# Two half-weighted top-2 expert layers around self-attention, with pre-normalisation

A Trainium2 kernel in raw Bass, and a series of changes to it. Each change is traced through the code, then its result is given.

The kernel runs two mixture-of-experts half-steps with an attention step between them, keeping the residual rows in `x` in SBUF. For each layer `f`, VectorE normalises rows and picks the top two experts, TensorE counts ranks and builds the token list, and Pool gathers rows from `xn_dram` and scatters results to `z_dram`. The expert loop runs over `NS` tiles: TensorE transposes and multiplies, ScalarE and VectorE split the transposed rows into `xt_hi` and `xt_lo`, VectorE adds the bias and ScalarE applies ReLU. Each engine has its own queue in the block, and counted semaphores such as `const_made`, `tp_copied`, `xt_made` and `sent_made` order the writes and reads of the shared buffers.

## The inputs

The reference program's inputs, by name, type and shape:

~~~text
L0_attn_x: float32 [4, 256, 512]
L0_attn_Wqkv: float32 [512, 384]
L0_attn_bqkv: float32 [384]
L0_attn_Wo: float32 [128, 512]
L0_attn_bo: float32 [512]
L0_ffn_W_gate: float32 [512, 8]
L0_ffn_b_gate: float32 [8]
L0_ffn_W_e: float32 [8, 512, 512]
L0_ffn_b_e: float32 [8, 512]
~~~

## The kernel

This version passes the check below. Parts that the changes do not touch are left out, as marked.

~~~python
from contextlib import ExitStack
import concourse.bass as bass
from concourse import mybir
P = 128
ALU = mybir.AluOpType
ACT = mybir.ActivationFunctionType
F32 = mybir.dt.float32
F32R = mybir.dt.float32r
BF16 = mybir.dt.bfloat16
I32 = mybir.dt.int32
U32 = mybir.dt.uint32
AX_X = mybir.AxisListType.X
EPS = 1e-5
TOP_K = 2
def macaron_kernel(nc, x_in, w_qkv, b_qkv, w_o, b_o, w_gate, b_gate, w_e, b_e, out):
    B, S, H = x_in.shape
    E, _, HO = w_e.shape
    D = w_o.shape[0]
    T = B * S
    NT = T // P
    NC = H // P
    TB = S // P
    J = NT * TOP_K
    JB = TB * TOP_K
    NS = T * TOP_K // P + E - 1
    WE = NC * H
    SCALE = float(D) ** -0.5
    HALF_MEAN = 0.5 / TOP_K
    NO_PAIR = 2 * TOP_K * T
# ... lines 30 to 33 left out
    with ExitStack() as ctx:
        def sb(name, shape, dt=F32, at=ctx):
            return at.enter_context(nc.sbuf_tensor(name, shape, dt))
        def psum(name, shape):
            return ctx.enter_context(nc.psum_tensor(name, shape, F32))
        def sem(name):
            return ctx.enter_context(nc.semaphore(name))
        xn_dram = [nc.dram_tensor(f"xn_dram{f}", [T, H], F32, kind="Internal") for f in range(2)]
        z_dram = [nc.dram_tensor(f"z_dram{f}", [TOP_K * T, H], F32, kind="Internal") for f in range(2)]
        XN = 4
        XG = 3
        YB = 3
        ZB = 2
        MR = 8
# ... lines 48 to 61 left out
        bqk = sb("bqk", [P, 2])
        stats = sb("stats", [P, MR, 6])
        mv = sb("mv", [P, MR, 2])
        var_eps = sb("var_eps", [P, MR])
        rstd = sb("rstd", [P, MR])
        neg_half = sb("neg_half", [P, TB])
        logit_t = sb("logit_t", [E, S])
        top = sb("top", [P, TB, 8])
        topi = sb("topi", [P, TB, 8], U32)
        topf = sb("topf", [P, TB, TOP_K])
        onehot = sb("onehot", [P, NT, TOP_K, E], BF16)
        ident = sb("ident", [P, P])
        before = sb("before", [P, P], BF16)
        ones = sb("ones", [P, P], BF16)
        iota_e = sb("iota_e", [P, E])
        iota_r = sb("iota_r", [P, P], BF16)
        iota_t = sb("iota_t", [P, NS])
        thresh = sb("thresh", [P, E, NT])
        part_id = sb("part_id", [P, 1])
# ... lines 81 to 133 left out
        def z_slot(f, i):
            if f == 0 or i < ZB:
                return z_rows[:, i % ZB, :, :]
            return z_mid[:, i - ZB, :, :] if i < ZB + 2 else z_last[:, i - ZB - 2, :, :]
# ... lines 138 to 144 left out
        y_ps = [y0_ps, qk_ps]
        be_ps = [y0_ps, qk_ps, v_ps, sp_ps]
        gate_ps = g_ps[0:E, 0:S]
        logit_ps = g_ps[:, S:S + TB * E].rearrange("p (t e) -> p t e", e=E)
        rank = rk_ps[:, 0:(NT + 1) * E].rearrange("p (t e) -> p t e", e=E)
        list_ps = g_ps[:, 0:2 * NS].rearrange("p (a t) -> p a t", a=2)
        PE_CONSTS = 3
        CONSTS = 12 + YB
        ATT_LOADS = 5
        x_in_sem = [sem(f"x_loaded{b}") for b in range(B)]
        gate_in = sem("gate_weights_loaded")
        be_in = sem("be_loaded")
        raw_in = [sem(f"raw_loaded{n}") for n in range(2 * E)]
        att_in = sem("attention_weights_loaded")
        const_made = sem("const_made")
        const_step = sem("const_step")
        be_done = sem("be_done")
# ... lines 162 to 212 left out
        out_stored = sem("out_stored")
        def of(kind, b):
            return [(kind, i) for i in range(TB * b, TB * (b + 1))]
        tp_uses = [u for b in range(B) for u in of("g0", b)] + [("exp0", t) for t in range(NS)]
# ... lines 217 to 225 left out
        def xn_slot(n):
            return n if n < NT else n % XN
        def xn_at(n):
            s = xn_slot(n)
            return xn[:, s, :] if s < XN else xn_more[:, s - XN, :]
        def last_in_slot(n):
            return next((m for m in range(n - 1, -1, -1) if xn_slot(m) == xn_slot(n)), None)
        def stores_from(s, upto):
            return sum(1 for n in range(upto) if xn_slot(n) == s and norms[n][0] != "att")
        SUM_END = [3, 5, 7]
        MARK_AT = 13
        WARM_SPLIT = 6
        WARM_ATT = 14
        WARM = [14, 10]
        AHEAD = 5
        DVE_HALVES = [1, 3, 5, 7, 12, 13, 14, 15]
        POOL_HALVES = [n for n in range(2 * E) if n not in DVE_HALVES]
        BE_ACT = [E - 2, E - 1]
        def half(w, n):
            return w[:, n * (WE // 2):(n + 1) * (WE // 2)]
        def split_lo(eng, n, done):
            eng.wait_ge(hi_made, n + 1)
            eng.tensor_tensor(half(wlo, n), half(raw, n), half(whi, n).bitcast(F32),
                              ALU.subtract).then_inc(done, 1)
        HEAD, STEP = 2, 6
        LOOPS = (NS - 1 - HEAD) // STEP
        REST = HEAD + LOOPS * STEP
        def slot_uses(ring, s):
            return sum(1 for t in range(NS) if t % ring == s)
        block = ctx.enter_context(nc.Block())
        @block.sync
        def _(sp):
# ... lines 258 to 271 left out
            sp.dma_start(bqk[:], b_qkv[0:2 * D].rearrange("(j d) -> d j", j=2),
                         allow_slow_non_contiguous=True).then_inc(att_in, 16)
            sp.dma_start(bv_bc[:], b_qkv[2 * D:3 * D].partition_broadcast(P)).then_inc(att_in, 16)
            sp.dma_start(bo_bc[:], b_o.partition_broadcast(P)).then_inc(att_in, 16)
            def wait_scatters(f):
                sp.wait_ge(sent_made, f + 1)
                counts = [sp.value_load(sent[0:1, s:s + 1], min_val=16 * (T * TOP_K // P // YB),
                                        max_val=16 * 2 * NS) for s in range(YB)]
                for s in range(YB):
                    sp.wait_ge(scattered[s], counts[s])
            def load_z(f, i):
                ring = (ZB, NT)[f]
                if f == 0 and i >= ZB:
                    sp.wait_ge(x_ffn, i - ZB + 1)
                if f and i == ZB + 2:
                    sp.wait_ge(tp_full, len(tp_uses))
# ... lines 288 to 303 left out
            for i in range(NT):
                sp.wait_ge(x_ffn, NT + i + 1)
                sp.dma_start(out_rows[i * P:(i + 1) * P, :], x[:, i, :]).then_inc(out_stored, 16)
            for s in range(YB):
                sp.wait_ge(scattered[s], 16 * 2 * slot_uses(YB, s))
            sp.wait_ge(out_stored, 16 * NT)
        @block.gpsimd
        def _(pool):
            steps = [0]
            def link(ins):
                steps[0] += 1
                ins.then_inc(const_step, 1)
                pool.wait_ge(const_step, steps[0])
            pool.memset(ones_row[:], 1.0).then_inc(const_made, 1)
            link(pool.memset(ident[:], 0.0))
            pool.affine_select(out=ident[:], in_=ident[:], compare_op=ALU.not_equal, fill=1.0, base=0,
                               pattern=[[-1, P]], channel_multiplier=1).then_inc(const_made, 1)
            link(pool.memset(ones[:], 1.0))
            pool.affine_select(out=before[:], in_=ones[:], compare_op=ALU.is_gt, fill=0.0, base=0,
                               pattern=[[1, P]], channel_multiplier=-1).then_inc(const_made, 1)
            pool.memset(neg_half[:], -0.5).then_inc(const_made, 1)
            pool.iota(iota_e[:], pattern=[[1, E]], base=0, channel_multiplier=0,
                      allow_small_or_imprecise_dtypes=True).then_inc(const_made, 1)
            pool.iota(iota_r[:], pattern=[[1, P]], base=0, channel_multiplier=0,
                      allow_small_or_imprecise_dtypes=True).then_inc(const_made, 1)
            pool.iota(iota_t[:], pattern=[[1, NS]], base=0, channel_multiplier=0,
                      allow_small_or_imprecise_dtypes=True).then_inc(const_made, 1)
            pool.iota(thresh[:], pattern=[[0, E], [P, NT]], base=0, channel_multiplier=0,
                      allow_small_or_imprecise_dtypes=True).then_inc(const_made, 1)
            pool.iota(part_id[:], pattern=[[0, 1]], base=0, channel_multiplier=1,
                      allow_small_or_imprecise_dtypes=True).then_inc(const_made, 1)
            pool.iota(place_id[:].rearrange("p (t k) -> p t k", k=TOP_K), pattern=[[P, NT], [T, TOP_K]],
                      base=-NO_PAIR, channel_multiplier=0,
                      allow_small_or_imprecise_dtypes=True).then_inc(const_made, 1)
            pool.memset(zeros_e[:], 0.0).then_inc(const_made, 1)
            for s in range(YB):
                pool.memset(sent_all[:, s:s + 1], 16.0 * slot_uses(YB, s)).then_inc(const_made, 1)
            pool.iota(slot_tiles[:], pattern=[[1, YB], [YB, -(-NS // YB)]], base=0, channel_multiplier=0,
                      allow_small_or_imprecise_dtypes=True).then_inc(const_made, 1)
            pool.wait_ge(const_made, CONSTS)
            def deviations(kind, b):
                n = norm_no[(kind, TB * b)]
                s = n % MR
                pool.wait_ge(var_made, n // TB + 1)
                if n >= MR:
                    pool.wait_ge(xn_made, n - MR + TB)
                pool.tensor_tensor(rstd[:, s:s + TB], var_eps[:, s:s + TB], neg_half[:], ALU.pow
                                   ).then_inc(rstd_made, 1)
            def gather(f, t):
                if t >= XG:
                    pool.wait_ge(tp_full, use_no[(f"exp{f}", t - XG)] + 1)
                pool.indirect_dma_start(
                    out=xg[:, t % XG, :], out_offset=None, in_=xn_dram[f][:, :],
                    in_offset=bass.IndirectOffsetOnAxis(ap=tok[:, t:t + 1], axis=0)
                ).then_inc(gathered[t % XG], 16)
            def scatter(f, t):
                pool.wait_ge(yrow_made, f * NS + t + 1)
                pool.indirect_dma_start(
                    out=z_dram[f][:, :], out_offset=bass.IndirectOffsetOnAxis(ap=place[:, t:t + 1], axis=0),
                    in_=yrow[:, t % YB, :], in_offset=None, bounds_check=TOP_K * T - 1, oob_is_err=False
                ).then_inc(scattered[t % YB], 16)
            def experts(f):
                pool.wait_ge(tok_made, f + 1)
                for s in range(NT):
                    pool.wait_ge(xn_stored[s], 16 * stores_from(s, len(norms) if f else NT))
                for t in range(XG + 1):
                    gather(f, t)
                for t in range(NS):
                    if t + XG + 1 < NS:
                        gather(f, t + XG + 1)
                    scatter(f, t)
            def sum_z(f, i):
                if f:
                    pool.wait_ge(z_in[1][i], 16)
                else:
                    pool.wait_ge(z_in[0][i % ZB], 16 * (i // ZB))
                z = z_slot(f, i)
                pool.tensor_tensor(z[:, 0, :], z[:, 0, :], z[:, 1, :], ALU.add).then_inc(z_summed, 1)
            def add_bo(b):
                for i in range(TB * b, TB * (b + 1)):
                    pool.wait_ge(xn_made, norm_no[("att", i)] + 1)
                    pool.tensor_tensor(x[:, i, :], x[:, i, :], bo_bc[:], ALU.add).then_inc(bo_added, 1)
            def attention_input(b):
                for i in range(TB * b, TB * (b + 1)):
                    sum_z(0, i)
                deviations("att", b)
# ... lines 390 to 413 left out
        def _(act):
            act.dma_start(be_bc[0:1, :], b_e.rearrange("(a e) h -> a (e h)", a=1)).then_inc(be_in, 16)
            act.dma_start(wg[:], w_gate.rearrange("(c p) e -> p c e", p=P)).then_inc(gate_in, 16)
            act.dma_start(bg[:], b_gate.rearrange("(e a) -> e a", a=1),
                          allow_slow_non_contiguous=True).then_inc(gate_in, 16)
            def split_hi(n):
                act.wait_ge(raw_in[n], 16)
                act.activation(half(whi, n), half(raw, n), ACT.Copy).then_inc(hi_made, 1)
            def store_xn(f, i):
                m = norm_no[(f"g{f}", i)]
                act.wait_ge(xn_made, m + 1)
                act.dma_start(xn_dram[f][i * P:(i + 1) * P, :], xn_at(m)
                              ).then_inc(xn_stored[xn_slot(m)], 16)
            def copy_gate(f, b):
                for i in range(TB * b, TB * (b + 1)):
# ... lines 429 to 433 left out
                    act.activation(xt_gate[:, :, (i % TB) * P:(i % TB + 1) * P],
                                   tp_ps[n % 2][:].rearrange("p (c t) -> p c t", c=NC),
                                   ACT.Copy).then_inc(tp_copied, 1)
            def copy_logits(f, b):
                m = f * B + b
                act.wait_ge(gate_done, m + 1)
                if m:
                    act.wait_ge(logit_done, m)
                act.activation(logit_t[:], gate_ps, ACT.Identity, bias=bg[:]).then_inc(gate_copied, 1)
            def copy_att(b):
                for i in range(TB * b, TB * (b + 1)):
                    n = use_no[("att", i)]
                    if b:
                        act.wait_ge(v_done, b)
                    act.wait_ge(tp_full, n + 1)
                    act.activation(xt_att[:, :, (i % TB) * P:(i % TB + 1) * P],
                                   tp_ps[n % 2][:].rearrange("p (c t) -> p c t", c=NC),
                                   ACT.Copy).then_inc(tp_copied, 1)
            def mark_partition(f):
                act.wait_ge(in_tile_made, f + 1)
                act.activation(mark[:, 0, :, :], in_tile[:], ACT.Identity, scale=part_id[:]
                               ).then_inc(mark_made, 1)
            def experts(f):
                n0 = use_no[(f"exp{f}", 0)]
                def hi_rows(t, full, done):
                    act.wait_ge(tp_full, full)
                    if done is not None:
                        act.wait_ge(exp_done, done)
                    act.activation(xt_hi[:, t % 2, :], tp_ps[(n0 + t) % 2][:], ACT.Copy
                                   ).then_inc(tp_copied, 1)
                def relu(t, made, sent):
                    act.wait_ge(ypre_made, made)
                    if sent is not None:
                        act.wait_ge(scattered[t % YB], sent)
                    act.activation(yrow[:, t % YB, :], ypre[:, t % 2, :], ACT.Relu,
                                   scale=HALF_MEAN).then_inc(yrow_made, 1)
                def sent(t):
                    return 16 * (f * slot_uses(YB, t % YB) + t // YB)
                def tile(t):
                    if t + 1 < NS:
                        hi_rows(t + 1, n0 + t + 2, f * NS + t or None)
                    relu(t, f * NS + t + 1, sent(t) or None)
                hi_rows(0, n0 + 1, None)
                for t in range(HEAD + STEP):
                    tile(t)
                with act.Fori(1, LOOPS) as r:
                    for j in range(STEP):
                        t = HEAD + j
                        hi_rows(t + 1, r * STEP + (n0 + t + 2), r * STEP + (f * NS + t))
                        relu(t, r * STEP + (f * NS + t + 1), r * (16 * STEP // YB) + sent(t))
                for t in range(REST, NS):
                    tile(t)
            def copy_qk(b):
                act.wait_ge(qk_done, b + 1)
                if b:
                    act.wait_ge(score_done, b)
                for j in range(2):
                    act.activation(qk[:, j, :], qk_ps[:, j * S:(j + 1) * S], ACT.Identity,
                                   bias=bqk[:, j:j + 1]).then_inc(qk_copied, 1)
# ... lines 493 to 522 left out
            for b in range(B):
                if b + 1 < B:
                    copy_att(b + 1)
                if b == 0:
                    for s in range(YB):
                        act.wait_ge(scattered[s], 16 * slot_uses(YB, s))
                softmax(b)
                if b >= 2:
# ... lines 531 to 548 left out
        def _(pe):
            def warm_up(n, bank=rk_ps):
                for _ in range(n):
                    pe.matmul(bank[:], ones[:], ones[:].unsqueeze(1).broadcast_to([P, 4, P]),
                              start=True, stop=True)
            def broadcast_be(e):
                if e >= len(be_ps):
                    pe.wait_ge(be_copied, e - len(be_ps) + 1)
                pe.matmul(be_ps[e % len(be_ps)][:], ones_row[:], be_bc[0:1, e * H:(e + 1) * H],
                          start=True, stop=True).then_inc(be_done, 1)
            def transpose_xn(kind, b):
                for i in range(TB * b, TB * (b + 1)):
                    n, m = use_no[(kind, i)], norm_no[(kind, i)]
                    pe.wait_ge(xn_made, m + 1)
                    if n >= 2:
                        if n - 2 in exp_uses:
                            pe.wait_ge(xt_made, exp_uses[n - 2] + 1)
                        else:
                            pe.wait_ge(tp_copied, n - 1)
                    for c in range(NC):
                        last = pe.transpose(tp_ps[n % 2][:, c * P:(c + 1) * P],
# ... lines 570 to 572 left out
            def gate(f, b):
                pe.wait_ge(tp_copied, use_no[(f"g{f}", TB * (b + 1) - 1)] + 1)
                if f * B + b:
                    pe.wait_ge(logit_read, f * B + b)
                for c in range(NC):
                    last = pe.matmul(gate_ps, wg[:, c, :], xt_gate[:, c, :],
                                     start=(c == 0), stop=(c == NC - 1))
                last.then_inc(gate_done, 1)
            def transpose_logits(f, b):
                pe.wait_ge(gate_copied, f * B + b + 1)
                for i in range(TB):
                    last = pe.transpose(logit_ps[:, i, :], logit_t[:, i * P:(i + 1) * P], ident[0:E, 0:E])
                last.then_inc(logit_done, 1)
# ... lines 586 to 600 left out
            def token_list(f):
                pe.wait_ge(mark_made, 2 * (f + 1))
                for j in range(J):
                    if j % JB == 0:
                        pe.wait_ge(row_hot_made, (f * J + j) // JB + 1)
                    last = pe.matmul(list_ps, row_hot[:, j, :], mark[:, :, j, :],
                                     start=(j == 0), stop=(j == J - 1))
                last.then_inc(list_done, 1)
                warm_up(WARM[f])
            def experts(f):
                n0 = use_no[(f"exp{f}", 0)]
                def transposes(t, landed, free_sem, free):
                    pe.wait_ge(gathered[t % XG], landed)
                    pe.wait_ge(free_sem, free)
                    for c in range(NC):
                        last = pe.transpose(tp_ps[(n0 + t) % 2][:, c * P:(c + 1) * P],
                                            xg[:, t % XG, c * P:(c + 1) * P], ident[:])
                    last.then_inc(tp_full, 1)
                def product(t, tile_no, copied, made, read):
                    e = pe.value_load(eid[0:1, bass.ds(tile_no, 1)], min_val=0, max_val=E - 1)
                    pe.wait_ge(tp_copied, copied)
                    if read is not None:
                        pe.wait_ge(ypre_made, read)
                    n = 0
                    for rows, w in ((xt_hi, whi), (xt_hi, wlo), (xt_lo, whi)):
                        if rows is xt_lo:
                            pe.wait_ge(xt_made, made)
                        for c in range(NC):
                            last = pe.matmul(y_ps[t % 2][:], rows[:, t % 2, c * P:(c + 1) * P],
                                             w[:, bass.ds(e * WE + c * H, H)],
                                             start=(n == 0), stop=(n == 3 * NC - 1))
                            n += 1
                    last.then_inc(exp_done, 1)
                def landed(t):
                    return 16 * (f * slot_uses(XG, t % XG) + t // XG + 1)
                def tile(t):
                    if t + 1 < NS:
                        if t:
                            transposes(t + 1, landed(t + 1), xt_made, f * NS + t)
                        else:
                            transposes(t + 1, landed(t + 1), tp_copied, n0)
                    product(t, t, n0 + t + 1, f * NS + t + 1, f * NS + t - 1 if f or t >= 2 else None)
                transposes(0, landed(0), tp_copied, n0 - 1)
                pe.wait_ge(eid_made, f + 1)
                if f == 0:
                    warm_up(WARM_SPLIT)
                    pe.wait_ge(lo_made_dve, len(DVE_HALVES))
                    pe.wait_ge(lo_made_pool, len(POOL_HALVES))
                    pe.wait_ge(be_copied, E - len(BE_ACT))
                    pe.wait_ge(be_copied_act, len(BE_ACT))
                for t in range(HEAD):
                    tile(t)
                with pe.Fori(0, LOOPS) as r:
                    for j in range(STEP):
                        t = HEAD + j
                        transposes(t + 1, r * (16 * STEP // XG) + landed(t + 1), xt_made,
                                   r * STEP + (f * NS + t))
                        product(t, r * STEP + t, r * STEP + (n0 + t + 1), r * STEP + (f * NS + t + 1),
                                r * STEP + (f * NS + t - 1))
                for t in range(REST, NS):
                    tile(t)
            def project_qk(b):
                pe.wait_ge(tp_copied, use_no[("att", TB * (b + 1) - 1)] + 1)
                if b:
                    pe.wait_ge(qk_copied, 2 * b)
                else:
                    pe.wait_ge(ypre_made, NS)
                if b >= 2:
                    pe.wait_ge(x_att, TB * (b - 1))
                for j in range(2):
                    for c in range(NC):
                        last = pe.matmul(qk_ps[:, j * S:(j + 1) * S], wqkv[:, c, j * D:(j + 1) * D],
                                         xt_att[:, c, :], start=(c == 0), stop=(c == NC - 1))
                last.then_inc(qk_done, 1)
            def project_v(b):
                if b:
                    pe.wait_ge(v_made, b)
                for i in range(TB):
                    for c in range(NC):
                        last = pe.matmul(v_ps[:, i * D:(i + 1) * D], xt_att[:, c, i * P:(i + 1) * P],
                                         wqkv[:, c, 2 * D:3 * D], start=(c == 0), stop=(c == NC - 1))
                last.then_inc(v_done, 1)
            def scores(b):
                pe.wait_ge(qk_copied, 2 * (b + 1))
                if b:
                    pe.wait_ge(ot_copied, b)
                for q in range(TB):
                    last = pe.matmul(sp_ps[:, q * S:(q + 1) * S], qk[:, 0, q * P:(q + 1) * P],
                                     qk[:, 1, :], start=True, stop=True)
                last.then_inc(score_done, 1)
            def transpose_prob(b):
                pe.wait_ge(prob_made, TB * (b + 1))
                for k in range(TB):
                    for q in range(TB):
                        last = pe.transpose(sp_ps[:, k * S + q * P:k * S + (q + 1) * P],
                                            prob[:, q, k * P:(k + 1) * P], ident[:])
                last.then_inc(pt_done, 1)
            def mix_v(b):
                pe.wait_ge(pt_copied, b + 1)
                pe.wait_ge(v_made, b + 1)
                for k in range(TB):
                    last = pe.matmul(sp_ps[:, 0:S], v_ring[b % 2][:, k, :], pt[:, k, :],
                                     start=(k == 0), stop=(k == TB - 1))
                last.then_inc(ot_done, 1)
            def project_out(b):
                pe.wait_ge(ot_copied, b + 1)
                pe.wait_ge(qk_copied, 2 * min(b + 2, B))
                if b:
                    pe.wait_ge(x_att, TB * b)
                for q in range(TB):
                    pe.matmul(y_ps[q][:], ot[:, q * P:(q + 1) * P], wo[:], start=True, stop=True
                              ).then_inc(wo_done, 1)
            pe.wait_ge(const_made, PE_CONSTS)
            warm_up(6)
            pe.wait_ge(be_in, 16)
            biases = list(range(E))
            for _ in range(2):
                broadcast_be(biases.pop(0))
            for b in range(B):
# ... lines 720 to 771 left out
        def _(dve):
            steps = [0]
            def step(ins):
                steps[0] += 1
                ins.then_inc(dve_step, 1)
                return steps[0]
            def link(ins):
                dve.wait_ge(dve_step, step(ins))
            def copy_be(e):
                dve.wait_ge(be_done, e + 1)
                dve.tensor_copy(be_bc[:, e * H:(e + 1) * H], be_ps[e % len(be_ps)][:]).then_inc(be_copied, 1)
            def moments(kind, b):
                n = norm_no[(kind, TB * b)]
                s = n % MR
                read = []
                for i in range(TB):
                    if (kind, b) == ("att", 0):
                        add_z(0, i)
                        dve.wait_ge(x_ffn, i + 1)
                    read.append(step(dve.bn_stats(stats[:, s + i, :], x[:, TB * b + i, :])))
                for i in range(TB):
                    dve.wait_ge(dve_step, read[i])
                    last = step(dve.bn_aggr(mv[:, s + i, :], stats[:, s + i, :]))
                dve.wait_ge(dve_step, last)
                if n >= MR:
                    dve.wait_ge(rstd_made, (n - MR) // TB + 1)
                dve.tensor_scalar(var_eps[:, s:s + TB], mv[:, s:s + TB, 1], EPS, None,
                                  ALU.add).then_inc(var_made, 1)
            def normalise(kind, b):
                for i in range(TB * b, TB * (b + 1)):
                    n = norm_no[(kind, i)]
# ... lines 803 to 808 left out
                    dve.tensor_scalar(xn_at(n), x[:, i, :], mv[:, s, 0:1], rstd[:, s:s + 1],
                                      ALU.subtract, ALU.mult).then_inc(xn_made, 1)
            def choose(f, b):
                m = f * B + b
                dve.wait_ge(logit_done, m + 1)
                tops = [step(dve.max(top[:, i, :], logit_ps[:, i, :])) for i in range(TB)]
                for i in range(TB):
                    dve.wait_ge(dve_step, tops[i])
                    last = dve.max_index(topi[:, i, :], top[:, i, :], logit_ps[:, i, :])
                    if i + 1 < TB:
                        step(last)
                last.then_inc(logit_read, 1)
                dve.wait_ge(logit_read, m + 1)
                link(dve.tensor_copy(topf[:], topi[:, :, 0:TOP_K]))
                dve.tensor_tensor(onehot[:, TB * b:TB * (b + 1), :, :],
                                  iota_e[:].unsqueeze(1).unsqueeze(1).broadcast_to([P, TB, TOP_K, E]),
                                  topf[:].unsqueeze(3).broadcast_to([P, TB, TOP_K, E]),
                                  ALU.is_equal).then_inc(onehot_made, 1)
            def pair_columns(b):
                return slice(JB * b, JB * (b + 1))
            def pick_rank(f, b):
                tiles = slice(TB * b, TB * (b + 1))
                dve.wait_ge(rank_done, f * B + b + 1)
                dve.tensor_tensor(picked[:, tiles], onehot[:, tiles],
                                  rank[:, tiles, :].unsqueeze(2).broadcast_to([P, TB, TOP_K, E]),
                                  ALU.mult).then_inc(rank_read, 1)
            def sum_rank(b):
                tiles = slice(TB * b, TB * (b + 1))
                return dve.tensor_reduce(rank_f[:, pair_columns(b)],
                                         picked[:, tiles].rearrange("p t k e -> p (t k) e"), AX_X, ALU.add)
            def rank_to_int(b):
                return dve.tensor_copy(rank_u[:, pair_columns(b)], rank_f[:, pair_columns(b)])
            def rank_row(b):
                return dve.tensor_single_scalar(slot_r[:, pair_columns(b)], rank_u[:, pair_columns(b)],
                                                P - 1, ALU.bitwise_and)
            def rank_tile(b):
                return dve.tensor_single_scalar(rank_t[:, pair_columns(b)], rank_u[:, pair_columns(b)],
                                                P.bit_length() - 1, ALU.logical_shift_right)
            def split_rank(f, b):
                pick_rank(f, b)
                dve.wait_ge(rank_read, f * (B + 1) + b + 1)
                link(sum_rank(b))
                link(rank_to_int(b))
                rank_row(b).then_inc(row_made, 1)
                step(rank_tile(b))
            def row_hots(f, b):
                dve.wait_ge(row_made, f * B + b + 1)
                dve.tensor_tensor(row_hot[:, pair_columns(b), :],
                                  iota_r[:].unsqueeze(1).broadcast_to([P, JB, P]),
                                  slot_r[:, pair_columns(b)].unsqueeze(2).broadcast_to([P, JB, P]),
                                  ALU.is_equal).then_inc(row_hot_made, 1)
            def tile_experts(f):
                link(dve.tensor_tensor(passed[:], iota_t[0:1, :].unsqueeze(2).broadcast_to([1, NS, E]),
                                       incl[0:1, :].unsqueeze(1).broadcast_to([1, NS, E]), ALU.is_ge))
                link(dve.tensor_reduce(eid_f[:], passed[:], AX_X, ALU.add))
                dve.tensor_scalar(eid[:], eid_f[:], float(E - 1), None, ALU.min).then_inc(eid_made, 1)
            def count_sent(f):
                link(dve.tensor_tensor(used[:], slot_tiles[:],
                                       incl[0:1, E - 1:E].unsqueeze(2).broadcast_to([1, YB, -(-NS // YB)]),
                                       ALU.is_lt))
                link(dve.tensor_reduce(sent_f[:], used[:], AX_X, ALU.add))
                if f == 0:
                    dve.tensor_scalar(sent[:], sent_f[:], 16.0, None, ALU.mult).then_inc(sent_made, 1)
                else:
                    link(dve.tensor_scalar(sent_f[:], sent_f[:], 16.0, None, ALU.mult))
                    dve.tensor_tensor(sent[:], sent_f[:], sent_all[:], ALU.add).then_inc(sent_made, 1)
            def route(f, halves_left):
                pick_rank(f, B - 1)
                dve.tensor_tensor(above[:], rank[:, NT, :].unsqueeze(2).broadcast_to([P, E, NT]),
                                  thresh[:], ALU.is_gt).then_inc(rank_read, 1)
                dve.wait_ge(rank_read, (f + 1) * (B + 1))
                rank_step = step(sum_rank(B - 1))
                tile_step = step(dve.tensor_reduce(ntile[:], above[:], AX_X, ALU.add))
                dve.wait_ge(dve_step, rank_step)
                rank_step = step(rank_to_int(B - 1))
                dve.wait_ge(dve_step, tile_step)
                tile_step = step(dve.tensor_tensor_scan(incl[:], ntile[:], zeros_e[:], 0.0, ALU.add, ALU.add))
                dve.wait_ge(dve_step, rank_step)
                rank_row(B - 1).then_inc(row_made, 1)
                dve.wait_ge(dve_step, tile_step)
                tile_step = step(dve.tensor_tensor(excl[:], incl[:], ntile[:], ALU.subtract))
                rank_step = step(rank_tile(B - 1))
                dve.wait_ge(dve_step, tile_step)
                link(dve.tensor_tensor(picked[:], onehot[:], excl[:].unsqueeze(1).unsqueeze(1)
                                       .broadcast_to([P, NT, TOP_K, E]), ALU.mult))
                link(dve.tensor_reduce(start_t[:], picked[:].rearrange("p t k e -> p (t k) e"), AX_X, ALU.add))
                link(dve.tensor_tensor(slot_t[:], start_t[:], rank_t[:], ALU.add))
                dve.tensor_tensor(in_tile[:], iota_t[:].unsqueeze(1).broadcast_to([P, J, NS]),
                                  slot_t[:].unsqueeze(2).broadcast_to([P, J, NS]), ALU.is_equal
                                  ).then_inc(in_tile_made, 1)
                dve.wait_ge(in_tile_made, f + 1)
                dve.tensor_tensor(mark[:, 1, :, :], in_tile[:],
                                  place_id[:].unsqueeze(2).broadcast_to([P, J, NS]),
                                  ALU.mult).then_inc(mark_made, 1)
                row_hots(f, B - 1)
                if f == 0:
                    tile_experts(f)
                dve.wait_ge(list_done, f + 1)
                link(dve.tensor_scalar(place_lo[:], list_ps[:, 0, :], float(NO_PAIR), None, ALU.add))
                link(dve.tensor_tensor(place[:], list_ps[:, 1, :], place_lo[:], ALU.add))
                dve.tensor_single_scalar(tok[:], place[:], T - 1, ALU.bitwise_and).then_inc(tok_made, 1)
                if f:
                    tile_experts(f)
                for n in halves_left:
                    split_lo(dve, n, lo_made_dve)
                count_sent(f)
            def experts(f):
                n0 = use_no[(f"exp{f}", 0)]
                def lo_rows(t, copied):
                    dve.wait_ge(tp_copied, copied)
                    dve.tensor_tensor(xt_lo[:, t % 2, :], tp_ps[(n0 + t) % 2][:],
                                      xt_hi[:, t % 2, :].bitcast(F32), ALU.subtract).then_inc(xt_made, 1)
                def bias(t, tile_no, done, used):
                    e = dve.value_load(eid[0:1, bass.ds(tile_no, 1)], min_val=0, max_val=E - 1)
                    dve.wait_ge(exp_done, done)
                    if used is not None:
                        dve.wait_ge(yrow_made, used)
                    dve.tensor_tensor(ypre[:, t % 2, :], y_ps[t % 2][:],
                                      be_bc[:, bass.ds(e * H, H)], ALU.add).then_inc(ypre_made, 1)
                def tile(t):
                    if t + 1 < NS:
                        lo_rows(t + 1, n0 + t + 2)
                    bias(t, t, f * NS + t + 1, f * NS + t - 1 if f or t >= 2 else None)
                dve.wait_ge(eid_made, f + 1)
                lo_rows(0, n0 + 1)
                for t in range(HEAD):
                    tile(t)
                with dve.Fori(0, LOOPS) as r:
                    for j in range(STEP):
                        t = HEAD + j
                        lo_rows(t + 1, r * STEP + (n0 + t + 2))
                        bias(t, r * STEP + t, r * STEP + (f * NS + t + 1), r * STEP + (f * NS + t - 1))
                for t in range(REST, NS):
                    tile(t)
            def add_z(f, i):
                if f == 0 and i < TB:
                    for k in range(TOP_K):
                        dve.wait_ge(z_first[i][k], 16)
                        done = dve.tensor_tensor(x[:, i, :], x[:, i, :], z_slot(0, i)[:, k, :], ALU.add)
                        if k + 1 < TOP_K:
                            link(done)
                    done.then_inc(x_ffn, 1)
                elif f == 0 or i in SUM_END:
                    dve.wait_ge(z_summed, NT - TB + SUM_END.index(i) + 1 if f else i - TB + 1)
                    dve.tensor_tensor(x[:, i, :], x[:, i, :], z_slot(f, i)[:, 0, :], ALU.add
                                      ).then_inc(x_ffn, 1)
                else:
                    dve.wait_ge(z_in[1][i], 16)
                    link(dve.tensor_tensor(x[:, i, :], x[:, i, :], z_slot(1, i)[:, 0, :], ALU.add))
                    dve.tensor_tensor(x[:, i, :], x[:, i, :], z_slot(1, i)[:, 1, :], ALU.add
                                      ).then_inc(x_ffn, 1)
            def add_z_batch(b):
                for i in range(TB * b, TB * (b + 1)):
                    add_z(0, i)
                dve.wait_ge(x_ffn, TB * (b + 1))
            def add_bv(b):
                dve.wait_ge(v_done, b + 1)
                if b >= 2:
                    dve.wait_ge(ot_done, b - 1)
                dve.tensor_tensor(v_ring[b % 2][:], v_ps[:, 0:TB * D].rearrange("p (t d) -> p t d", t=TB),
                                  bv_bc[:].unsqueeze(1).broadcast_to([P, TB, D]), ALU.add
                                  ).then_inc(v_made, 1)
# ... lines 971 to 977 left out
            for _ in range(2):
                copy_be(biases.pop(0))
            dve.wait_ge(const_made, CONSTS)
            todo = list(DVE_HALVES)
            split_lo(dve, todo.pop(0), lo_made_dve)
# ... lines 983 to 999 left out
            for s in range(YB):
                dve.wait_ge(scattered[s], 16 * slot_uses(YB, s))
            add_bv(0)
            for b in range(B):
# ... lines 1004 to 1006 left out
                link(dve.tensor_reduce(smax[:], sp_ps[:].rearrange("p (q k) -> p q k", q=TB), AX_X, ALU.max))
                dve.tensor_scalar(nmax[:], smax[:], -SCALE, None, ALU.mult).then_inc(nmax_made, 1)
                if b:
                    dve.wait_ge(x_att, TB * b)
# ... lines 1011 to 1028 left out
                for q in range(TB):
# ... lines 1030 to 1032 left out
                    dve.scalar_tensor_tensor(out=x[:, i, :], in0=y_ps[q][:], scalar=pinv[:, q:q + 1],
                                             in1=x[:, i, :], op0=ALU.mult, op1=ALU.add).then_inc(x_att, 1)
            dve.wait_ge(x_att, TB * B)
            moments("g1", B - 1)
# ... lines 1037 to 1045 left out
            for i in range(NT):
                add_z(1, i)
_INS = ['L0_attn_x', 'L0_attn_Wqkv', 'L0_attn_bqkv', 'L0_attn_Wo', 'L0_attn_bo',
        'L0_ffn_W_gate', 'L0_ffn_b_gate', 'L0_ffn_W_e', 'L0_ffn_b_e']
def kernel(**inputs):
    import numpy as _np
    import concourse.bacc as _bacc
    from concourse import mybir as _mybir
    from concourse.bass_utils import run_bass_kernel_spmd as _run
    nc = _bacc.Bacc("TRN2", target_bir_lowering=False, num_devices=1)
    arrays, args = {}, []
    for name in _INS:
        a = _np.ascontiguousarray(inputs[name])
        arrays[f"in_{name}_dram"] = a
        args.append(nc.dram_tensor(f"in_{name}_dram", a.shape, _mybir.dt.from_np(a.dtype),
                                   kind="ExternalInput").ap())
    out = nc.dram_tensor("out_0_dram", inputs['L0_attn_x'].shape, _mybir.dt.float32,
                         kind="ExternalOutput").ap()
    macaron_kernel(nc, *args, out)
    r = _run(nc, [arrays], core_ids=[0])
    return r.results[0]["out_0_dram"]
~~~

## The check

Each version is built for the chip and then run in the instruction-level simulator with its race detector on. The run must end, and the outputs must be finite and agree with the reference within bounds. A version can fail by a data race (a PSUM bank conflict among them), a semaphore race, a deadlock, NaN or inf, wrong values, a read of memory that it has not written, or a refusal by the build. The simulator fills memory that was never written with NaN and refuses most reads of bytes that still belong to an earlier tile.

## Change 1, to the kernel above

~~~diff
--- before.py
+++ after.py
@@ -324,6 +324,9 @@
             pool.memset(neg_half[:], -0.5).then_inc(const_made, 1)
             pool.iota(iota_e[:], pattern=[[1, E]], base=0, channel_multiplier=0,
                       allow_small_or_imprecise_dtypes=True).then_inc(const_made, 1)
+            link(pool.memset(ones[:], 1.0))
+            pool.affine_select(out=before[:], in_=ones[:], compare_op=ALU.is_gt, fill=0.0, base=0,
+                               pattern=[[1, P]], channel_multiplier=-1).then_inc(const_made, 1)
             pool.iota(iota_r[:], pattern=[[1, P]], base=0, channel_multiplier=0,
                       allow_small_or_imprecise_dtypes=True).then_inc(const_made, 1)
             pool.iota(iota_t[:], pattern=[[1, NS]], base=0, channel_multiplier=0,
~~~

The change adds a second memset of `ones` and a second `affine_select` into `before`, with its own increment of `const_made`, after `iota_e`. Two things are to be checked: whether the second writes of `ones` and `before` are ordered against TensorE's reads after its `PE_CONSTS` wait, and whether `const_made` reaching `CONSTS` still means that every constant, `slot_tiles` included, has been written.

TensorE's first wait asks `const_made` for 3: `ones_row`, `ident` and the first `before`. The added writes come later on Pool and wait for nothing of TensorE, so `warm_up(6)` is unordered with the rewriting of `ones`. The added `affine_select` also makes 16 increments against `CONSTS` = 15, so the count can be met with `slot_tiles` unwritten. The first of these places is a fault.

An earlier one lies on Pool's own queue. The first `affine_select` into `before` reads `ones`; behind it come `neg_half`, `iota_e` and the added `link(pool.memset(ones[:], 1.0))`. A `link` waits after its instruction, so the last wait passed is for `const_step` 2, raised by the first memset of `ones`, ahead of that read. The new write of `ones` is unordered with the read: a data race.

It is met first, because TensorE's reads start only after that same `affine_select` completes. A chip would not be harmed by this pair: each Q7 core finishes its share before its next instruction, and 1.0 replaces 1.0.

Verdict: it fails with a data race.

Result: the version failed with a data race.

~~~text
RaceCondition: Single-core race (core 0)
WRITE(ones) without proper synchronization with prior op READ(ones) which is Pool instruction #10, but this WRITE is only synchronized with Pool instructions through #9.
Prior Instruction I-208 :  PL TensorScalarAffineSelect wait:S[const_step]>=2 out=[dt.bfloat16@before_set:[[128, 128], [1, 128]]] in=[R[Pool_zero], dt.bfloat16@ones_set:[[128, 128], [1, 128]]] base=0 pattern=[[1, 128]] channel_multiplier=-1 compare_op=AluOpType.is_gt fill_value=nan  update:S[const_made]++1
Current Instruction I-211 :  PL Memset out=[dt.bfloat16@ones_set:[[128, 128], [1, 128]]] mode=Const constant=16256  update:S[const_step]++1
~~~

## Change 2, to the kernel above

~~~diff
--- before.py
+++ after.py
@@ -68,7 +68,6 @@
         logit_t = sb("logit_t", [E, S])
         top = sb("top", [P, TB, 8])
         topi = sb("topi", [P, TB, 8], U32)
-        topf = sb("topf", [P, TB, TOP_K])
         onehot = sb("onehot", [P, NT, TOP_K, E], BF16)
         ident = sb("ident", [P, P])
         before = sb("before", [P, P], BF16)
@@ -234,9 +233,9 @@
             return sum(1 for n in range(upto) if xn_slot(n) == s and norms[n][0] != "att")
         SUM_END = [3, 5, 7]
         MARK_AT = 13
+        WARM = [14, 10]
         WARM_SPLIT = 6
         WARM_ATT = 14
-        WARM = [14, 10]
         AHEAD = 5
         DVE_HALVES = [1, 3, 5, 7, 12, 13, 14, 15]
         POOL_HALVES = [n for n in range(2 * E) if n not in DVE_HALVES]
@@ -819,10 +818,9 @@
                         step(last)
                 last.then_inc(logit_read, 1)
                 dve.wait_ge(logit_read, m + 1)
-                link(dve.tensor_copy(topf[:], topi[:, :, 0:TOP_K]))
                 dve.tensor_tensor(onehot[:, TB * b:TB * (b + 1), :, :],
                                   iota_e[:].unsqueeze(1).unsqueeze(1).broadcast_to([P, TB, TOP_K, E]),
-                                  topf[:].unsqueeze(3).broadcast_to([P, TB, TOP_K, E]),
+                                  topi[:, :, 0:TOP_K].unsqueeze(3).broadcast_to([P, TB, TOP_K, E]),
                                   ALU.is_equal).then_inc(onehot_made, 1)
             def pair_columns(b):
                 return slice(JB * b, JB * (b + 1))
@@ -848,7 +846,6 @@
                 pick_rank(f, b)
                 dve.wait_ge(rank_read, f * (B + 1) + b + 1)
                 link(sum_rank(b))
-                link(rank_to_int(b))
                 rank_row(b).then_inc(row_made, 1)
                 step(rank_tile(b))
             def row_hots(f, b):
~~~

The change builds `onehot` from `topi` without the copy `topf`, moves the `WARM` line, and removes the `rank_to_int(b)` call from `split_rank`. Two things are to be checked: whether `rank_u[:, pair_columns(b)]` holds the current ranks when `rank_row` and `rank_tile` read it in `split_rank`, and whether `is_equal` compares U32 `topi` with F32 `iota_e` by value.

`rank_row(b)` and `rank_tile(b)` both read `rank_u[:, pair_columns(b)]`, which is columns `JB * b` up to `JB * (b + 1)`. `rank_to_int(b)` fills exactly those columns by copying from `rank_f`. `split_rank` now goes from `link(sum_rank(b))` straight to `rank_row(b)`. The call that stays, `rank_to_int(B - 1)` in `route`, fills only the last batch's columns.

`route` waits for `rank_read` at `(f + 1) * (B + 1)`, yet gives only two increments itself, so `split_rank` supplies those of the batches before the last. At `f` = 0, `b` = 0, `sum_rank(0)` writes `rank_f`, and `rank_row(0)` then applies `bitwise_and` to columns of `rank_u` that were never written. The check refuses that read.

The comparison in `choose` is harmless. The Trainium skill's VectorE page says that the engine computes in FP32 and converts integer operands, exactly below 2^24. Expert indices lie below `E`, so U32 `topi` matches `iota_e` by value, and the wait on `logit_read` covers the last `max_index`.

Verdict: it reads memory that it has not written, or goes out of bounds.

Result: the version read memory that it had not written, or went out of bounds.

~~~text
RuntimeError: Attempt to read data for sbuf tensor rank_u (id: 42) accessed memory that's uninitialized
~~~

## Change 3, to the kernel above

~~~diff
--- before.py
+++ after.py
@@ -783,12 +783,7 @@
             def moments(kind, b):
                 n = norm_no[(kind, TB * b)]
                 s = n % MR
-                read = []
-                for i in range(TB):
-                    if (kind, b) == ("att", 0):
-                        add_z(0, i)
-                        dve.wait_ge(x_ffn, i + 1)
-                    read.append(step(dve.bn_stats(stats[:, s + i, :], x[:, TB * b + i, :])))
+                read = [step(dve.bn_stats(stats[:, s + i, :], x[:, TB * b + i, :])) for i in range(TB)]
                 for i in range(TB):
                     dve.wait_ge(dve_step, read[i])
                     last = step(dve.bn_aggr(mv[:, s + i, :], stats[:, s + i, :]))
@@ -857,21 +852,6 @@
                                   iota_r[:].unsqueeze(1).broadcast_to([P, JB, P]),
                                   slot_r[:, pair_columns(b)].unsqueeze(2).broadcast_to([P, JB, P]),
                                   ALU.is_equal).then_inc(row_hot_made, 1)
-            def tile_experts(f):
-                link(dve.tensor_tensor(passed[:], iota_t[0:1, :].unsqueeze(2).broadcast_to([1, NS, E]),
-                                       incl[0:1, :].unsqueeze(1).broadcast_to([1, NS, E]), ALU.is_ge))
-                link(dve.tensor_reduce(eid_f[:], passed[:], AX_X, ALU.add))
-                dve.tensor_scalar(eid[:], eid_f[:], float(E - 1), None, ALU.min).then_inc(eid_made, 1)
-            def count_sent(f):
-                link(dve.tensor_tensor(used[:], slot_tiles[:],
-                                       incl[0:1, E - 1:E].unsqueeze(2).broadcast_to([1, YB, -(-NS // YB)]),
-                                       ALU.is_lt))
-                link(dve.tensor_reduce(sent_f[:], used[:], AX_X, ALU.add))
-                if f == 0:
-                    dve.tensor_scalar(sent[:], sent_f[:], 16.0, None, ALU.mult).then_inc(sent_made, 1)
-                else:
-                    link(dve.tensor_scalar(sent_f[:], sent_f[:], 16.0, None, ALU.mult))
-                    dve.tensor_tensor(sent[:], sent_f[:], sent_all[:], ALU.add).then_inc(sent_made, 1)
             def route(f, halves_left):
                 pick_rank(f, B - 1)
                 dve.tensor_tensor(above[:], rank[:, NT, :].unsqueeze(2).broadcast_to([P, E, NT]),
@@ -901,17 +881,16 @@
                                   place_id[:].unsqueeze(2).broadcast_to([P, J, NS]),
                                   ALU.mult).then_inc(mark_made, 1)
                 row_hots(f, B - 1)
-                if f == 0:
-                    tile_experts(f)
+                link(dve.tensor_tensor(passed[:], iota_t[0:1, :].unsqueeze(2).broadcast_to([1, NS, E]),
+                                       incl[0:1, :].unsqueeze(1).broadcast_to([1, NS, E]), ALU.is_ge))
+                link(dve.tensor_reduce(eid_f[:], passed[:], AX_X, ALU.add))
+                dve.tensor_scalar(eid[:], eid_f[:], float(E - 1), None, ALU.min).then_inc(eid_made, 1)
                 dve.wait_ge(list_done, f + 1)
                 link(dve.tensor_scalar(place_lo[:], list_ps[:, 0, :], float(NO_PAIR), None, ALU.add))
                 link(dve.tensor_tensor(place[:], list_ps[:, 1, :], place_lo[:], ALU.add))
                 dve.tensor_single_scalar(tok[:], place[:], T - 1, ALU.bitwise_and).then_inc(tok_made, 1)
-                if f:
-                    tile_experts(f)
                 for n in halves_left:
                     split_lo(dve, n, lo_made_dve)
-                count_sent(f)
             def experts(f):
                 n0 = use_no[(f"exp{f}", 0)]
                 def lo_rows(t, copied):
~~~

The change takes the `add_z` calls and `x_ffn` waits out of `moments`, inlines `tile_experts` in `route` ahead of the `list_done` wait for both layers, and removes `count_sent`. Two things are to be checked: whether `sent` and `sent_made` are still produced for `wait_scatters`, and whether the first `TB` tiles of `x` receive their first-layer sums, with `x_ffn` counted, before `bn_stats` reads them.

`wait_scatters(f)`, SP's gate between the scatters into `z_dram` and the loads from it, begins with `sp.wait_ge(sent_made, f + 1)`. That count fits one increment per layer, given by `count_sent(f)` at the end of `route`. The diff deletes the call and both `.then_inc(sent_made, 1)` lines. For `f` = 0 SP asks for 1 while the semaphore stays at 0, so no row of `z_dram[0]` is loaded. `z_first[0][0]` never reaches 16 and `z_in[0]` never rises. Pool's `sum_z(0, TB)` stops, `z_summed` stays 0, and VectorE's `add_z(0, TB)` waits for 1 for ever: a deadlock.

`moments` held the `add_z(0, i)` calls for `i` below `TB`, each raising `x_ffn` by one ahead of `bn_stats`. Their removal closes a second circle: `load_z(0, ZB)` asks for `x_ffn` at 1, `add_z(0, TB)` waits for `z_summed`, and that sum waits for the load. The `sent_made` wait is met first because it stands before every such load.

Verdict: it deadlocks.

Result: the version deadlocked.

~~~text
DeadlockException: Deadlock detected!
simulate(): machine quiescent with 45 timeline(s) still parked — deadlock:
  core 0 I-2131: parked on DeviceAcquire { device: Engine { engine: PE, component: WAIT_STAGE }, role: OTHER, parts: DeviceParts { mask: 65535, mode: 0 } }
  core 0 I-2131: parked on SemWait { wait: SyncWait { sync_type: semaphore, id: 180, ant_name: Some("z_first0_0"), wait_mode: sem_ge_imm, wait_value: Some(16), wait_reg: None }, receive_overhead_ns: 29 }
  core 0 I-2132: parked on DeviceAcquire { device: Engine { engine: PE, component: WAIT_STAGE }, role: OTHER, parts: DeviceParts { mask: 65535, mode: 0 } }
  core 0 I-2133: parked on DeviceAcquire { device: Engine { engine: PE, component: WAIT_STAGE }, role: OTHER, parts: DeviceParts { mask: 65535, mode: 0 } }
[cut]
~~~
